# A change to a kernel

A Trainium2 kernel in Tile for eight cores. Each change is traced through the code before it is run; then its result is given, and at the end why.

## The inputs

From the reference program:

~~~python
kernel_name = 'mk_decoder_postln_d1_seqx_r8_10b8e0'
~~~

The reference program's inputs, by name, type and shape, before any split over the cores:

~~~text
x: bfloat16 [16, 128, 256]
ctx_512: bfloat16 [16, 128, 64]
L0_attn_W_in: bfloat16 [9248, 256]
L0_attn_conv_w: bfloat16 [512, 1, 4]
L0_attn_conv_b: bfloat16 [512]
L0_attn_A_log: bfloat16 [32]
L0_attn_D_param: bfloat16 [512]
L0_attn_dt_bias: bfloat16 [32]
L0_attn_W_out: bfloat16 [256, 512]
L0_ffn_gate: bfloat16 [8, 256]
L0_ffn_expert_bias: bfloat16 [8]
L0_ffn_w1: bfloat16 [8, 128, 256]
L0_ffn_w2: bfloat16 [8, 256, 128]
L0_ffn_w3: bfloat16 [8, 128, 256]
L0_ffn_shared_w1: bfloat16 [128, 256]
L0_ffn_shared_w2: bfloat16 [256, 128]
L0_ffn_shared_w3: bfloat16 [128, 256]
~~~

## The kernel

This version passes the check below.

~~~python
import numpy as np
import ml_dtypes
import concourse.bass as bass
import concourse.tile as tile
from concourse import mybir
BF = mybir.dt.bfloat16
F32 = mybir.dt.float32
ACTF = mybir.ActivationFunctionType
ALU = mybir.AluOpType
AX = mybir.AxisListType
ALL8 = ("core_a", "core_b", "hbm")
GROUPS = [list(range(8))]
BIG = -30000.0
def input_shard_spec():
    return {
        "L0_attn_conv_w": (ALL8, None, None),
        "L0_attn_conv_b": (ALL8,),
        "L0_attn_A_log": (ALL8,),
        "L0_attn_D_param": (ALL8,),
        "L0_attn_dt_bias": (ALL8,),
    }
def _bf(a):
    return np.ascontiguousarray(np.asarray(a, dtype=np.float32).astype(ml_dtypes.bfloat16))
def _constants():
    k = np.arange(128)
    ident = np.eye(128)
    decl = np.zeros((128, 128))
    decl[:64, :64] = np.eye(64)
    decl[:64, 64:] = np.eye(64)
    for a in range(2):
        decl[64 + 3 * a : 67 + 3 * a, 64 * a : 64 * a + 64] = 1
    decr = np.zeros((128, 2, 192))
    kk, ll = np.meshgrid(np.arange(64), np.arange(64), indexing="ij")
    m = np.where(ll < kk, BIG, 0.0)
    decr[:64, :, 0:64] = m[:, None, :]
    decr[:64, :, 64:128] = m[:, None, :]
    for p in range(2):
        for s in range(3):
            decr[70 + 2 * s + p, p, 64:192] = -1
            decr[76 + 2 * s + p, p, 0:64] = -1
    g = (k // 8) % 4
    maskq = (g[:, None] == np.arange(4)[None, :]).astype(np.float32)
    nsel = -((k % 32)[:, None] == np.arange(4)[None, :]).astype(np.float32)
    nsel = np.repeat(nsel[:, :, None], 128, axis=2).reshape(128, 512)
    big = np.concatenate([4 * ident, decl, decr.reshape(128, 384), maskq, nsel], axis=1)
    tri = (k[:, None] <= k[None, :]).astype(np.float32)
    tri = np.ascontiguousarray(np.concatenate([tri[:, 64:128], tri], axis=1))
    return _bf(ident), _bf(big), tri
def kernel(tc, ins, outs):
    nc = tc.nc
    out = outs[0]
    x = ins["x"]
    W = ins["L0_attn_W_in"]
    cid, cbig, ctri = _constants()
    d_id = nc.inline_tensor(cid, "c_id")
    d_big = nc.inline_tensor(cbig, "c_big")
    d_tri = nc.inline_tensor(ctri, "c_tri")
    NCB = cbig.shape[1]
    scr = nc.dram_tensor("scr", [3, 64, 192], BF)
    from contextlib import ExitStack
    with ExitStack() as es:
        P = es.enter_context(tc.sbuf_pool(name="persist", bufs=1))
        WK = es.enter_context(tc.sbuf_pool(name="work", bufs=2))
        PPH = es.enter_context(tc.psum_pool(name="pph", bufs=4))
        PSY = es.enter_context(tc.psum_pool(name="psy", bufs=1))
        PTL = es.enter_context(tc.psum_pool(name="ptl", bufs=3))
        def mk(pool, nm):
            def f(dt=F32):
                return pool.tile([128, 512 if dt == F32 else 1024], dt, name=nm, tag=nm)
            return f
        pph, ptl = mk(PPH, "phps"), mk(PTL, "tlps")
        cnt = [0]
        mode = ["alt"]
        def evac(o, i):
            cnt[0] += 1
            act = {"alt": cnt[0] % 2 == 1, "act": True, "dve": False, "act2": cnt[0] % 3 != 0}[mode[0]]
            if act:
                nc.scalar.copy(o, i)
            else:
                nc.vector.tensor_copy(o, i)
        idt = P.tile([128, 128], BF, name="idt")
        cst = P.tile([128, NCB], BF, name="cst")
        tri = P.tile([128, 192], F32, name="tri")
        xT = [P.tile([128, 2, 1024], BF, name=f"xT{h}") for h in range(2)]
        wB = P.tile([128, 4, 256], BF, name="wB")
        wC = P.tile([128, 4, 256], BF, name="wC")
        wv = P.tile([64, 256], BF, name="wv")
        wg = P.tile([68, 256], BF, name="wg")
        xown = P.tile([128, 2, 256], BF, name="xown")
        ctx = P.tile([128, 2, 64], BF, name="ctx")
        cw = P.tile([128, 4], BF, name="cw")
        dcol = P.tile([128, 1], BF, name="dcol")
        cbL = P.tile([128, 128], BF, name="cbL")
        ones = P.tile([128, 512], BF, name="ones")
        dtb = P.tile([128, 4], BF, name="dtb")
        alog = P.tile([128, 4], BF, name="alog")
        ebias = P.tile([128, 8], BF, name="ebias")
        gn = P.tile([8, 256], BF, name="gn")
        woT = P.tile([128, 4, 256], BF, name="woT")
        w1T = P.tile([128, 2, 1152], BF, name="w1T")
        w3T = P.tile([128, 2, 1152], BF, name="w3T")
        w2T = P.tile([128, 9, 256], BF, name="w2T")
        nc.gpsimd.dma_start(idt[:], d_id[:, :])
        pid = nc.scalar.partition_id()
        xf = x.rearrange("b l d -> (b l) d")
        T = nc.sync.dma_start_transpose
        T(xT[0][:], xf[0:1024, :])
        nc.scalar.dma_start(
            wC[:], W[bass.ds(pid * 512 + 5120, 512), :].rearrange("(h n) d -> n h d", h=4)
        )
        nc.scalar.dma_start(
            wB[:], W[bass.ds(pid * 512 + 1024, 512), :].rearrange("(h n) d -> n h d", h=4)
        )
        nc.scalar.dma_start(wg[0:64, :], W[bass.ds(pid * 64 + 512, 64), :])
        nc.scalar.dma_start(wg[64:68, :], W[bass.ds(pid * 4 + 9216, 4), :])
        nc.scalar.dma_start(wv[:], W[bass.ds(pid * 64, 64), :])
        spid = nc.sync.partition_id()
        for t in range(2):
            nc.sync.dma_start(xown[:, t, :], x[bass.ds(spid + 8 * t, 1), :, :].rearrange("o l d -> (o l) d"))
            nc.sync.dma_start(
                ctx[:, t, :], ins["ctx_512"][bass.ds(spid + 8 * t, 1), :, :].rearrange("o l d -> (o l) d")
            )
        T(xT[1][:], xf[1024:2048, :])
        T(w1T[:, :, 0:1024], ins["L0_ffn_w1"].rearrange("e h d -> (e h) d"))
        T(w1T[:, :, 1024:1152], ins["L0_ffn_shared_w1"][:, :])
        T(w3T[:, :, 0:1024], ins["L0_ffn_w3"].rearrange("e h d -> (e h) d"))
        T(w3T[:, :, 1024:1152], ins["L0_ffn_shared_w3"][:, :])
        T(w2T[:, 0:8, :].rearrange("h e d -> h (e d)"), ins["L0_ffn_w2"].rearrange("e d h -> (e d) h"))
        T(w2T[:, 8, :], ins["L0_ffn_shared_w2"][:, :])
        T(woT[:], ins["L0_attn_W_out"][:, :])
        nc.gpsimd.dma_start(cst[:], d_big[:, :])
        nc.gpsimd.dma_start(dtb[:], ins["L0_attn_dt_bias"][:].unsqueeze(0).to_broadcast([128, 4]))
        nc.gpsimd.dma_start(alog[:], ins["L0_attn_A_log"][:].unsqueeze(0).to_broadcast([128, 4]))
        nc.gpsimd.dma_start(tri[:], d_tri[:, :])
        cwd = ins["L0_attn_conv_w"].rearrange("c o k -> c (o k)")
        dpd = ins["L0_attn_D_param"][:].unsqueeze(1)
        cbd = ins["L0_attn_conv_b"][:].unsqueeze(0)
        nc.vector.memset(cbL[:], 0.0)
        nc.vector.memset(ones[:], 1.0)
        mhalf = P.tile([128, 1], F32, name="mhalf")
        nc.vector.memset(mhalf[:], -0.5)
        nc.gpsimd.dma_start(cw[:], cwd.unsqueeze(0).to_broadcast([2, 64, 4]))
        nc.gpsimd.dma_start(dcol[:], dpd.unsqueeze(0).to_broadcast([2, 64, 1]))
        nc.gpsimd.dma_start(cbL[0:1, :], cbd.unsqueeze(1).to_broadcast([1, 2, 64]))
        nc.scalar.preload_act_table_set("natural_log_exp_and_others")
        idn = idt[:]
        id4 = cst[:, 0:128]
        decl_c = cst[:, 128:256]
        decr_c = cst[:, 256:640].rearrange("k (p l) -> k p l", p=2)
        maskq = cst[:, 640:644]
        nsel = cst[:, 644:1156].rearrange("k (g t) -> k g t", g=4)
        decL = P.tile([128, 16, 2, 64], BF, name="decL")
        decR = P.tile([128, 2, 16, 192], BF, name="decR")
        Mt = [P.tile([128, 2, 256], BF, name=f"Mt{i}") for i in range(4)]
        for m in Mt:
            nc.vector.memset(m[:, :, 0:64], 0.0)
        V1 = [P.tile([128, 8, 2, 32], BF, name=f"V1_{h}") for h in range(2)]
        V2 = [P.tile([128, 8, 2, 32], BF, name=f"V2_{h}") for h in range(2)]
        vT = [P.tile([128, 4, 131], BF, name=f"vT{h}") for h in range(2)]
        for h in range(2):
            nc.vector.memset(V1[h][:], 0.0)
            nc.vector.memset(V2[h][:], 0.0)
            nc.vector.memset(vT[h][:, :, 0:3], 0.0)
        nc.gpsimd.tensor_copy(
            decL[0:82].rearrange("k i a m -> k i (a m)"),
            decl_c[0:82].unsqueeze(1).to_broadcast([82, 16, 128]),
        )
        for p in range(2):
            nc.gpsimd.tensor_copy(
                decR[0:82, p], decr_c[0:82, p].unsqueeze(1).to_broadcast([82, 16, 192])
            )
        nA = P.tile([128, 4], F32, name="nA")
        nc.scalar.activation(nA[:], alog[:], ACTF.Exp)
        nc.vector.tensor_scalar(nA[:], nA[:], -1.0, None, ALU.mult)
        dg = P.tile([128, 4, 128], BF, name="dg")
        DD = P.tile([128, 128], BF, name="DD")
        WT = P.tile([128, 2, 8, 128], BF, name="WT")
        WvT = P.tile([128, 2, 64], BF, name="WvT")
        WgT = P.tile([128, 2, 68], BF, name="WgT")
        def wtrans():
            for c, src in ((1, wC), (0, wB)):
                pt = pph(BF)
                for kt in range(2):
                    for hd in range(4):
                        q = (kt * 4 + hd) * 128
                        nc.tensor.transpose(pt[:, q : q + 128], src[:, hd, kt * 128 : kt * 128 + 128], idn)
                pv = pt[:].rearrange("p (k h n) -> p k h n", k=2, h=4)
                if c:
                    nc.vector.tensor_copy(WT[:, :, 4:8, :], pv)
                else:
                    nc.scalar.copy(WT[:, :, 0:4, :], pv)
            pt = ptl(BF)
            ptv = pt[:, 0:128].rearrange("p (k c) -> p k c", k=2)
            for kt in range(2):
                nc.tensor.transpose(ptv[:, kt, :], wv[:, kt * 128 : kt * 128 + 128], idn[0:64, 0:64])
            nc.vector.tensor_copy(WvT[:], ptv)
        def wgtrans():
            pt = ptl(BF)
            ptv = pt[:, 0:136].rearrange("p (k c) -> p k c", k=2)
            for kt in range(2):
                nc.tensor.transpose(ptv[:, kt, :], wg[:, kt * 128 : kt * 128 + 128], idn[0:68, 0:68])
            nc.vector.tensor_copy(WgT[:], ptv)
        graw = P.tile([128, 16, 64], BF, name="graw")
        dts = P.tile([128, 16, 4], F32, name="dts")
        def gates(g):
            gp = ptl()
            gpv = gp[:].rearrange("p (i c) -> p i c", i=4)
            for i in range(4):
                for kt in range(2):
                    o = (4 * (g % 2) + i) * 128
                    nc.tensor.matmul(
                        gpv[:, i, 0:68], xT[g // 2][:, kt, o : o + 128], WgT[:, kt, :],
                        start=(kt == 0), stop=(kt == 1),
                    )
            nc.vector.tensor_tensor(
                dts[:, 4 * g : 4 * g + 4, :], gpv[:, :, 64:68],
                dtb[:].unsqueeze(1).to_broadcast([128, 4, 4]), ALU.add,
            )
            nc.scalar.copy(graw[:, 4 * g : 4 * g + 4, :], gpv[:, :, 0:64])
        softd = {}
        sp = P.tile([128, 64], F32, name="sp")
        ld = P.tile([128, 2, 16, 2], F32, name="ld")
        S = P.tile([64, 3, 192], BF, name="S")
        r1 = P.tile([64, 192], F32, name="r1")
        def softplus():
            dtf = dts[:].rearrange("p s h -> p (s h)")
            nc.vector.scalar_tensor_tensor(sp[:], dtf, -1.0, dtf, ALU.mult, ALU.min)
            nc.scalar.activation(sp[:], sp[:], ACTF.Exp)
            softd["ln"] = nc.scalar.activation(sp[:], sp[:], ACTF.Ln, bias=1.0)
            yield 1
            nc.vector.scalar_tensor_tensor(sp[:], dtf, 0.0, sp[:], ALU.max, ALU.add)
            nc.vector.tensor_tensor(
                ld[:].rearrange("t p i a -> t i p a"),
                sp[:].rearrange("t (i p a) -> t i p a", p=2, a=2),
                nA[:].rearrange("t (p a) -> t p a", p=2).unsqueeze(1).to_broadcast([128, 16, 2, 2]),
                ALU.mult,
            )
            yield 1
        def cumsum():
            cp = ptl()
            nc.tensor.matmul(
                cp[0:64, 0:192], ld[:].rearrange("t p i a -> t (p i a)"), tri[:], start=True, stop=True
            )
            nc.vector.tensor_copy(S[:, 0, :], cp[0:64, 0:192])
            nc.vector.tensor_tensor(r1[:], cp[0:64, 0:192], S[:, 0, :], ALU.subtract)
            nc.vector.tensor_copy(S[:, 1, :], r1[:])
            nc.vector.tensor_tensor(r1[:], r1[:], S[:, 1, :], ALU.subtract)
            nc.vector.tensor_copy(S[:, 2, :], r1[:])
            nc.gpsimd.dma_start(scr.rearrange("s q l -> q s l"), S[:])
            sL = scr.rearrange("s (p r) l -> (s p) r l", p=2)
            sR = scr.rearrange("s (q a) l -> a s q l", a=2)
            Rv = decR[:].rearrange("k p i l -> k (p i) l")
            Lv = decL[:].rearrange("k i a m -> k (i a) m")
            for a in range(2):
                nc.sync.dma_start(Rv[64 + 3 * a : 67 + 3 * a], sR[a])
            nc.sync.dma_start(Lv[70:76], sL[:, :, 64:128])
            nc.sync.dma_start(Lv[76:82], sL[:, :, 128:192])
        nc.gpsimd.dma_start(gn[:], ins["L0_ffn_gate"][:, :])
        nc.gpsimd.dma_start(ebias[:], ins["L0_ffn_expert_bias"][:].unsqueeze(0).to_broadcast([128, 8]))
        def diags():
            for k in range(4):
                nc.vector.tensor_scalar(dg[:, k, :], idn, cw[:, k : k + 1], None, ALU.mult)
            nc.vector.tensor_scalar(DD[:], idn, dcol[:], None, ALU.mult)
        bcs = {}
        vss = {}
        def bcproj(g):
            h, q = g // 2, g % 2
            for hd in range(4):
                t = P.tile([128, 2, 512], BF, name=f"bc{g}_{hd}")
                for c in range(2):
                    pb = pph()
                    for kt in range(2):
                        nc.tensor.matmul(
                            pb[:], WT[:, kt, c * 4 + hd, :], xT[h][:, kt, q * 512 : q * 512 + 512],
                            start=(kt == 0), stop=(kt == 1),
                        )
                    evac(t[:, c, :], pb[:])
                bcs[g, hd] = t
                yield 1
        gs = P.tile([128, 16, 64], BF, name="gs")
        gth = P.tile([128, 16, 64], BF, name="gth")
        ysend = [P.tile([128, 8, 64], BF, name=f"ysend{h}") for h in range(2)]
        yrecv = [P.tile([128, 8, 64], BF, name=f"yrecv{h}") for h in range(2)]
        ypsd = {}
        def vconv(h):
            vp = pph()
            for q in range(2):
                for kt in range(2):
                    nc.tensor.matmul(
                        vp[64 * q : 64 * q + 64, :], WvT[:, kt, :],
                        xT[h][:, kt, 512 * q : 512 * q + 512],
                        start=(kt == 0), stop=(kt == 1),
                    )
            yield 1
            nc.scalar.copy(vT[h][:, :, 3:131], vp[:].rearrange("p (i t) -> p i t", i=4))
            cv = pph()
            nc.tensor.matmul(cv[:], cbL[:], ones[:], start=True, stop=False)
            for k in range(4):
                nc.tensor.matmul(
                    cv[:], dg[:, k, :], vT[h][:, :, k : k + 128], start=False, stop=(k == 3)
                )
            yield 1
            vth = WK.tile([128, 512], BF, name="vth")
            vs = vss[h] = P.tile([128, 4, 128], BF, name=f"vs{h}")
            nc.scalar.activation(vth[:], cv[:], ACTF.Tanh, scale=0.5)
            nc.vector.scalar_tensor_tensor(
                vs[:].rearrange("p i t -> p (i t)"), vth[:], 1.0, cv[:], ALU.add, ALU.mult
            )
            yield 1
            vtp = pph(BF)
            for i in range(4):
                nc.tensor.transpose(vtp[:, i * 128 : i * 128 + 128], vs[:, i, :], idn)
            vv = vtp[:, 0:512].rearrange("p (i q r a c) -> p a q i r c", i=4, q=2, r=2, a=2)
            for q in range(2):
                sl = slice(4 * q, 4 * q + 4)
                nc.scalar.copy(V1[h][0:64, sl, :, 0:16], vv[0:64, 0, q])
                nc.vector.tensor_copy(V1[h][64:128, sl, :, 16:32], vv[0:64, 1, q])
                nc.scalar.copy(V2[h][0:64, sl, :, 0:16], vv[64:128, 0, q])
                nc.vector.tensor_copy(V2[h][64:128, sl, :, 16:32], vv[64:128, 1, q])
        mi = [0]
        def slots(h):
            vs = vss[h]
            yps = PSY.tile([128, 512], F32, name="yps", tag="yps")
            yq = yps[:].rearrange("p (q i c) -> p q i c", q=2, i=4)
            yv = yps[:].rearrange("p (s c) -> p s c", s=8)
            for i in range(4):
                nc.tensor.matmul(
                    yq[:, :, i, :], vs[:, i, :], DD[:], start=(i == 0), stop=False,
                    skip_group_check=True,
                )
            def ymm(sl, M):
                for p in range(2):
                    last = sl == 7 and p == 1
                    nc.tensor.matmul(
                        yv[:, sl, 32 * p : 32 * p + 32], M[:, p, 128:256], V1[h][:, sl, p, :],
                        start=False, stop=False, skip_group_check=True,
                    )
                    nc.tensor.matmul(
                        yv[:, sl, 32 * p : 32 * p + 32], M[:, p, 0:128], V2[h][:, sl, p, :],
                        start=False, stop=last, skip_group_check=True,
                    )
            prev = []
            for n in range(4):
                cur = []
                decs = []
                for sl in (2 * n, 2 * n + 1):
                    slot = 8 * h + sl
                    dp = pph()
                    nc.tensor.matmul(
                        dp[:, 0:384], decL[0:82, slot].rearrange("k a m -> k (a m)"),
                        decR[0:82, :, slot, :], start=True, stop=True,
                    )
                    dec = WK.tile([128, 2, 192], BF, name="dec", bufs=4)
                    nc.scalar.activation(
                        dec[:], dp[:, 0:384].rearrange("p (r l) -> p r l", r=2), ACTF.Exp
                    )
                    decs.append(dec)
                for sl in (2 * n, 2 * n + 1):
                    slot = 8 * h + sl
                    g = slot // 4
                    o = 128 * (slot % 4)
                    cb = pph()
                    for p in range(2):
                        for a in range(2):
                            b = bcs[g, 2 * p + a]
                            ps = slice(64 * a, 64 * a + 64)
                            nc.tensor.matmul(
                                cb[ps, p * 192 : p * 192 + 64], b[:, 0, o + 64 : o + 128],
                                b[:, 1, o + 64 : o + 128], start=True, stop=True,
                            )
                            nc.tensor.matmul(
                                cb[ps, p * 192 + 64 : p * 192 + 192], b[:, 0, o : o + 64],
                                b[:, 1, o : o + 128], start=True, stop=True,
                            )
                    M = Mt[mi[0] % 4]
                    mi[0] += 1
                    nc.vector.tensor_tensor(
                        M[:, :, 64:256], cb[:, 0:384].rearrange("p (r l) -> p r l", r=2),
                        decs[sl - 2 * n][:], ALU.mult,
                    )
                    cur.append((sl, M))
                for a in prev:
                    ymm(*a)
                prev = cur
                if n == 1:
                    hs = slice(8 * h, 8 * h + 8)
                    nc.scalar.activation(gth[:, hs], graw[:, hs], ACTF.Tanh, scale=0.5)
                    nc.vector.scalar_tensor_tensor(
                        gs[:, hs], gth[:, hs], 1.0, graw[:, hs], ALU.add, ALU.mult
                    )
                yield 1
            for a in prev:
                ymm(*a)
            nc.vector.tensor_tensor(ysend[h][:], yv, gs[:, 8 * h : 8 * h + 8, :], ALU.mult)
        def a2a(h):
            with tc.collective(replica_groups=GROUPS, shared_outs=[yrecv[h][:]], sems=1) as cc:
                (rs,) = cc.sems
                inc = cc.remote_dma_broadcast_einops(
                    yrecv[h][:], ysend[h][:], remote_sem=rs, rearrange="R p S c -> S p R c"
                )
                cc.wait_inc(rs, inc, acquire=[yrecv[h][:]])
        mrep = [P.tile([128, 2, 4, 32], BF, name=f"mrep{t}") for t in range(2)]
        for t in range(2):
            nc.gpsimd.memset(mrep[t][:], 0.0)
        def layernorm(src, dst, eps):
            st = WK.tile([128, 6], F32, name="st")
            mv = WK.tile([128, 2], F32, name="mv")
            nc.vector.bn_stats(st[:], src)
            nc.vector.bn_aggr(mv[:], st[:])
            nc.vector.tensor_scalar(mv[:, 1:2], mv[:, 1:2], eps, None, ALU.add)
            nc.gpsimd.tensor_tensor(mv[:, 1:2], mv[:, 1:2], mhalf[:], ALU.pow)
            nc.vector.tensor_scalar(dst, src, mv[:, 0:1], mv[:, 1:2], ALU.subtract, ALU.mult)
        ebh = P.tile([128, 8], F32, name="ebh")
        nc.gpsimd.tensor_scalar(ebh[:], ebias[:], 0.5, None, ALU.add)
        osend = [P.tile([128, 256], BF, name=f"osend{h}") for h in range(2)]
        oall = [P.tile([128, 8, 256], BF, name=f"oall{h}") for h in range(2)]
        def tail(t, ps, ps2):
            yT = WK.tile([128, 4, 128], BF, name="yT")
            yr = yrecv[t][:].rearrange("p s c -> p (s c)")
            ap_ = ps()
            nc.tensor.matmul(ap_[:, 0:256], id4, xown[:, t, :], start=True, stop=False)
            pt = ps(BF)
            for c in range(4):
                nc.tensor.transpose(pt[:, c * 128 : c * 128 + 128], yr[:, c * 128 : c * 128 + 128], idn)
            nc.scalar.copy(yT[:], pt[:, 0:512].rearrange("p (c t) -> p c t", c=4))
            yield 1
            for c in range(4):
                nc.tensor.matmul(ap_[:, 0:256], yT[:, c, :], woT[:, c, :], start=False, stop=(c == 3))
            x1 = WK.tile([128, 256], BF, name="x1")
            layernorm(ap_[:, 0:256], x1[:], 16e-5)
            yield 2
            pt = ps(BF)
            for i in range(2):
                nc.tensor.transpose(pt[:, i * 128 : i * 128 + 128], x1[:, i * 128 : i * 128 + 128], idn)
            qT = WK.tile([128, 2, 128], BF, name="qT")
            nc.scalar.copy(qT[:], pt[:, 0:256].rearrange("p (i t) -> p i t", i=2))
            yield 1
            ex = WK.tile([128, 32, 128], BF, name="ex")
            def fwd(i, j):
                pb = ps()
                r = slice(32 * j, 32 * j + 32)
                nc.tensor.matmul(
                    pb[:], qT[r, i, :], kblk[r, t, i].rearrange("p g t -> p (g t)"),
                    start=True, stop=True,
                )
                nc.vector.tensor_reduce(
                    mrep[t][:, i, j, 0:4], pb[:].rearrange("p (h t) -> p h t", h=4), AX.X, ALU.max
                )
            def mtr(i):
                pt = ps(BF)
                nc.tensor.transpose(pt[:, 0:128], mrep[t][:, i].rearrange("p j h -> p (j h)"), idn)
                nc.vector.tensor_copy(mT[:, t, i], pt[:, 0:128])
            def bwd(i, js):
                pbs = [ps() for _ in js]
                for g in range(4):
                    for j, pb in zip(js, pbs):
                        r = slice(32 * j, 32 * j + 32)
                        nc.tensor.matmul(
                            pb[:, g * 128 : g * 128 + 128], kblk[r, t, i, g], qT[r, i, :],
                            start=(g == 0), stop=False, skip_group_check=True,
                        )
                for g in range(4):
                    for j, pb in zip(js, pbs):
                        r = slice(32 * j, 32 * j + 32)
                        nc.tensor.matmul(
                            pb[:, g * 128 : g * 128 + 128], nsel[r, g], mT[r, t, i],
                            start=False, stop=(g == 3), skip_group_check=True,
                        )
                for j, pb in zip(js, pbs):
                    k0 = 4 * (4 * i + j)
                    nc.scalar.activation(
                        ex[:, k0 : k0 + 4, :], pb[:].rearrange("p (h t) -> p h t", h=4), ACTF.Exp,
                        scale=float(8 ** -0.5),
                    )
            with tc.If(flag[0] > 0):
                for i in range(2):
                    for j in range(4):
                        fwd(i, j)
                    mtr(i)
            for i in range(2):
                for jj in range(2):
                    bwd(i, (2 * jj, 2 * jj + 1))
                    yield 2
            if t:
                nc.scalar.preload_act_table_set("silu_and_others")
            av = ps()
            avv = av[:, 0:288].rearrange("p (h d) -> p h d", h=32)
            for hh_ in range(32):
                nc.tensor.matmul(
                    avv[:, hh_, :], ex[:, hh_, :], vaug[:, t, hh_ // 4, :], start=True, stop=True
                )
            yield 1
            rc = WK.tile([128, 32], F32, name="rc")
            nc.vector.reciprocal(rc[:].unsqueeze(2), avv[:, :, 8:9])
            xp = WK.tile([128, 256], F32, name="xp")
            nc.vector.tensor_tensor(
                xp[:].rearrange("p (h d) -> p h d", h=32), avv[:, :, 0:8],
                rc[:].unsqueeze(2).to_broadcast([128, 32, 8]), ALU.mult,
            )
            nc.vector.tensor_tensor(xp[:], xp[:], x1[:], ALU.add)
            x2 = WK.tile([128, 256], BF, name="x2")
            layernorm(xp[:], x2[:], 1e-5)
            yield 3
            pt = ps(BF)
            for i in range(2):
                nc.tensor.transpose(pt[:, i * 128 : i * 128 + 128], x2[:, i * 128 : i * 128 + 128], idn)
            x2T = WK.tile([128, 2, 128], BF, name="x2T")
            nc.scalar.copy(x2T[:], pt[:, 0:256].rearrange("p (i t) -> p i t", i=2))
            yield 1
            groups = [(8,), (0, 1), (2, 3), (4, 5), (6, 7)]
            hh = WK.tile([128, 9, 128], BF, name="hh")
            sl = WK.tile([128, 9, 128], BF, name="sl")
            hT = WK.tile([128, 9, 128], BF, name="hT")
            mms = {}
            opd = []
            def mm(k):
                e0, n = groups[k][0], 128 * len(groups[k])
                pb = mms[k] = ps()
                for c, wT in enumerate((w1T, w3T)):
                    for kt in range(2):
                        nc.tensor.matmul(
                            pb[:, 256 * c : 256 * c + n], x2T[:, kt, :],
                            wT[:, kt, e0 * 128 : e0 * 128 + n], start=(kt == 0), stop=(kt == 1),
                        )
            def glu(k):
                pb = mms[k]
                for q, e in enumerate(groups[k]):
                    nc.scalar.activation(
                        sl[:, e, :], pb[:, q * 128 : q * 128 + 128],
                        ACTF.Silu if t else ACTF.Tanh,
                        scale=s1[:, e : e + 1] if e < 8 else (1.0 if t else 0.5),
                    )
                e0, n = groups[k][0], 128 * len(groups[k])
                src = sl[:, e0 : e0 + len(groups[k]), :].rearrange("p e n -> p (e n)")
                if t == 0:
                    g1 = WK.tile([128, 256], F32, name="g1")
                    nc.vector.scalar_tensor_tensor(
                        g1[:, 0:n], src, 1.0, pb[:, 0:n], ALU.add, ALU.mult
                    )
                    src = g1
                for q, e in enumerate(groups[k]):
                    b_ = pb[:, 256 + q * 128 : 256 + q * 128 + 128]
                    sv = src[:, q * 128 : q * 128 + 128]
                    if e < 8:
                        nc.vector.scalar_tensor_tensor(
                            hh[:, e, :], sv, (s1 if t else s2)[:, e : e + 1], b_, ALU.mult, ALU.mult
                        )
                    elif t:
                        nc.vector.tensor_tensor(hh[:, e, :], sv, b_, ALU.mult)
                    else:
                        nc.vector.scalar_tensor_tensor(hh[:, e, :], sv, 0.5, b_, ALU.mult, ALU.mult)
            def tr(k):
                pt = ps2(BF)
                for q, e in enumerate(groups[k]):
                    nc.tensor.transpose(pt[:, q * 128 : q * 128 + 128], hh[:, e, :], idn)
                e0, ne = groups[k][0], len(groups[k])
                (nc.scalar.copy if k % 2 else nc.vector.tensor_copy)(
                    hT[:, e0 : e0 + ne, :], pt[:, 0 : ne * 128].rearrange("p (e n) -> p e n", e=ne)
                )
            def w2mm(k):
                if not opd:
                    opd.append(ps2())
                    nc.tensor.matmul(opd[0][:, 0:256], idn, x2[:], start=True, stop=False)
                for e in groups[k]:
                    nc.tensor.matmul(
                        opd[0][:, 0:256], hT[:, e, :], w2T[:, e, :], start=False, stop=(e == 7)
                    )
            gp = ps2()
            for kt in range(2):
                nc.tensor.matmul(gp[:, 0:8], x2T[:, kt, :], gT[:, kt, :], start=(kt == 0), stop=(kt == 1))
            mm(0)
            mm(1)
            sg = WK.tile([128, 8], F32, name="sg")
            sb = WK.tile([128, 8], F32, name="sb")
            m8 = WK.tile([128, 8], F32, name="m8")
            s1 = WK.tile([128, 8], F32, name="s1")
            s2 = WK.tile([128, 8], F32, name="s2")
            nc.scalar.activation(sg[:], gp[:, 0:8], ACTF.Tanh, scale=0.5)
            nc.vector.scalar_tensor_tensor(sb[:], sg[:], 0.5, ebh[:], ALU.mult, ALU.add)
            nc.vector.max(m8[:], sb[:])
            nc.vector.tensor_scalar(s2[:], sb[:], m8[:, 1:2], 0.5 if t else 0.25, ALU.is_ge, ALU.mult)
            nc.vector.scalar_tensor_tensor(s1[:], sg[:], 1.0, s2[:], ALU.add, ALU.mult)
            if t:
                mm(2)
                mm(3)
            else:
                nc.vector.scalar_tensor_tensor(s2[:], s1[:], 2.0, s1[:], ALU.mult, ALU.mult)
            yield 1
            glu(0)
            glu(1)
            yield 1
            for k in range(5):
                tr(k)
                if t and k:
                    w2mm(k - 1)
                nxt = k + 4 if t else k + 2
                if nxt < 5:
                    mm(nxt)
                if k + 2 < 5:
                    glu(k + 2)
                yield 1
            if t:
                w2mm(4)
            else:
                for k in range(5):
                    w2mm(k)
            op_ = opd[0]
            yield 1
            layernorm(op_[:, 0:256], osend[t][:], 1e-5)
            with tc.collective(replica_groups=GROUPS, shared_outs=[oall[t][:]], sems=1) as cc:
                (rs,) = cc.sems
                inc = cc.remote_dma_broadcast_einops(
                    oall[t][:], osend[t][:], remote_sem=rs, repeat="R p c -> S p R c"
                )
                cc.wait_inc(rs, inc, acquire=[oall[t][:]])
            nc.sync.dma_start(out.rearrange("(t r) l d -> t l r d", t=2)[t], oall[t][:])
        gT = P.tile([128, 2, 8], BF, name="gT")
        krep = P.tile([128, 2, 2, 128], BF, name="krep")
        kblk = P.tile([128, 2, 2, 4, 128], BF, name="kblk")
        vaug = P.tile([128, 2, 8, 9], BF, name="vaug")
        crep = P.tile([128, 2, 8, 4, 8], BF, name="crep")
        csq = P.tile([128, 2, 64], F32, name="csq")
        cn = P.tile([128, 16], F32, name="cn")
        cm = P.tile([128, 1], BF, name="cm")
        cx = P.tile([1, 1], F32, name="cx")
        cf = P.tile([1, 1], mybir.dt.int32, name="cf")
        flag = [None]
        mT = P.tile([128, 2, 2, 128], BF, name="mT")
        def prep():
            yield 1
            pt = ptl(BF)
            for kt in range(2):
                nc.tensor.transpose(pt[:, kt * 8 : kt * 8 + 8], gn[:, kt * 128 : kt * 128 + 128], idn[0:8, 0:8])
            nc.vector.tensor_copy(gT[:], pt[:, 0:16].rearrange("p (k e) -> p k e", k=2))
            nc.gpsimd.memset(vaug[:], 1.0)
            nc.gpsimd.memset(mT[:], 0.0)
            nc.gpsimd.tensor_tensor(csq[:], ctx[:], ctx[:], ALU.mult)
            nc.vector.tensor_reduce(
                cn[:], csq[:].rearrange("p t (k d) -> p (t k) d", k=8), AX.X, ALU.add
            )
            nc.vector.tensor_reduce(cm[:], cn[:], AX.X, ALU.max)
            yield 1
            pt = ptl(BF)
            nc.tensor.transpose(pt[0:1, 0:128], cm[:], idn)
            nc.vector.tensor_reduce(cx[:], pt[0:1, 0:128], AX.X, ALU.max)
            nc.vector.tensor_scalar(cf[:], cx[:], 185.0, None, ALU.is_gt)
            flag[0] = nc.values_load(
                cf[0:1, 0:1], engines=(mybir.EngineType.PE, mybir.EngineType.DVE), min_val=0, max_val=1,
                skip_runtime_bounds_check_because="the flag is 0 or 1",
            )
            for t in range(2):
                c8 = ctx[:, t, :].rearrange("p (k d) -> p k d", k=8)
                nc.gpsimd.tensor_copy(vaug[:, t, :, 0:8], c8)
                for gg in range(4):
                    nc.gpsimd.tensor_copy(crep[:, t, :, gg, :], c8)
                yield 1
                pt = ptl(BF)
                for i in range(2):
                    nc.tensor.transpose(
                        pt[:, i * 128 : i * 128 + 128],
                        crep[:, t, 4 * i : 4 * i + 4].rearrange("p k g d -> p (k g d)"), idn,
                    )
                nc.scalar.copy(krep[:, t], pt[:, 0:256].rearrange("p (i t) -> p i t", i=2))
                for i in range(2):
                    nc.gpsimd.tensor_tensor(
                        kblk[:, t, i], krep[:, t, i].unsqueeze(1).to_broadcast([128, 4, 128]),
                        maskq.unsqueeze(2).to_broadcast([128, 4, 128]), ALU.mult,
                    )
        def run(g, n=10**9):
            for _ in range(n):
                if next(g, 0) == 0:
                    return False
            return True
        def chain(*gs_):
            for g in gs_:
                yield from g
        def weave(main, side):
            main = chain(main)
            for w in side:
                for _ in range(w):
                    if not run(main, 1):
                        return
            run(main)
        with tc.manual_schedule(
            engines={mybir.EngineType.PE, mybir.EngineType.Activation, mybir.EngineType.DVE}
        ):
            wm = ptl()
            for _ in range(9):
                nc.tensor.matmul(wm[:], ones[:, 0:128], ones[:], start=True, stop=True)
            wtrans()
            wgtrans()
            gates(0)
            gates(1)
            diags()
            m = chain(bcproj(0), bcproj(1))
            v = chain(vconv(0))
            s_ = softplus()
            run(m, 2)
            gates(2)
            gates(3)
            run(s_, 1)
            run(m, 1)
            run(s_, 1)
            mode[0] = "act"
            run(m, 1)
            cumsum()
            run(m, 1)
            mode[0] = "alt"
            run(v, 1)
            while run(m, 1):
                run(v, 1)
            run(v)
        with tc.manual_schedule(
            engines={mybir.EngineType.PE, mybir.EngineType.Activation, mybir.EngineType.DVE}
        ):
            s0 = slots(0)
            p = prep()
            run(s0, 1)
            run(p, 1)
            run(s0, 1)
            run(p)
            for h in range(2):
                nc.gpsimd.tensor_copy(yrecv[h][:, 0, 0:2], Mt[3][:, 0, 254:256])
                nc.gpsimd.tensor_copy(yrecv[h][:, 0, 0:1], w1T[:, 0, 1151:1152])
                nc.gpsimd.tensor_copy(yrecv[h][:, 0, 0:2], w3T[:, 0, 1150:1152])
                nc.gpsimd.tensor_copy(yrecv[h][:, 0, 0:2], w2T[:, 8, 0:2])
                nc.gpsimd.tensor_copy(yrecv[h][:, 0, 0:2], woT[:, 0, 0:2])
            run(s0)
            a2a(0)
            t0 = chain(tail(0, ptl, ptl))
            m = chain(bcproj(2), bcproj(3), vconv(1), slots(1))
            mode[0] = "act2"
            run(m, 3)
            weave(m, t0)
            mode[0] = "alt"
            a2a(1)
            run(t0, 2)
            t1 = chain(tail(1, pph, ptl))
            for _ in range(9):
                run(t1, 1)
                run(t0, 1)
            run(t0)
            run(t1)
~~~

## The check

Each version is built for the chip and then run in the instruction-level simulator with its race detector on. The run must end, and the outputs must be finite and agree with the reference within bounds. A version can fail by a data race, a semaphore race, a deadlock, NaN or inf, wrong values, a read of memory that it has not written, or a refusal by the build. The simulator fills memory that was never written with NaN and refuses most reads of bytes that still belong to an earlier tile. Tile gives a tile its slot at its first write; tiles of one tag take their slots in the order in which the code first writes them, while other ready work may be reordered; a deadlock over slots is found when the kernel is built.

## Change 1, to the kernel above

~~~diff
--- before.py
+++ after.py
@@ -42,17 +42,19 @@
     maskq = (g[:, None] == np.arange(4)[None, :]).astype(np.float32)
     nsel = -((k % 32)[:, None] == np.arange(4)[None, :]).astype(np.float32)
     nsel = np.repeat(nsel[:, :, None], 128, axis=2).reshape(128, 512)
-    big = np.concatenate([4 * ident, decl, decr.reshape(128, 384), maskq, nsel], axis=1)
+    dec = np.concatenate([decl, decr.reshape(128, 384)], axis=1)[:82]
+    big = np.concatenate([4 * ident, maskq, nsel], axis=1)
     tri = (k[:, None] <= k[None, :]).astype(np.float32)
     tri = np.ascontiguousarray(np.concatenate([tri[:, 64:128], tri], axis=1))
-    return _bf(ident), _bf(big), tri
+    return _bf(ident), _bf(dec), _bf(big), tri
 def kernel(tc, ins, outs):
     nc = tc.nc
     out = outs[0]
     x = ins["x"]
     W = ins["L0_attn_W_in"]
-    cid, cbig, ctri = _constants()
+    cid, cdec, cbig, ctri = _constants()
     d_id = nc.inline_tensor(cid, "c_id")
+    d_dec = nc.inline_tensor(cdec, "c_dec")
     d_big = nc.inline_tensor(cbig, "c_big")
     d_tri = nc.inline_tensor(ctri, "c_tri")
     NCB = cbig.shape[1]
@@ -80,6 +82,7 @@
                 nc.vector.tensor_copy(o, i)
         idt = P.tile([128, 128], BF, name="idt")
         cst = P.tile([128, NCB], BF, name="cst")
+        cdc = P.tile([82, 512], BF, name="cdc")
         tri = P.tile([128, 192], F32, name="tri")
         xT = [P.tile([128, 2, 1024], BF, name=f"xT{h}") for h in range(2)]
         wB = P.tile([128, 4, 256], BF, name="wB")
@@ -102,25 +105,25 @@
         w2T = P.tile([128, 9, 256], BF, name="w2T")
         nc.gpsimd.dma_start(idt[:], d_id[:, :])
         pid = nc.scalar.partition_id()
+        spid = nc.sync.partition_id()
         xf = x.rearrange("b l d -> (b l) d")
         T = nc.sync.dma_start_transpose
-        T(xT[0][:], xf[0:1024, :])
         nc.scalar.dma_start(
             wC[:], W[bass.ds(pid * 512 + 5120, 512), :].rearrange("(h n) d -> n h d", h=4)
         )
+        T(xT[0][:], xf[0:1024, :])
         nc.scalar.dma_start(
             wB[:], W[bass.ds(pid * 512 + 1024, 512), :].rearrange("(h n) d -> n h d", h=4)
         )
         nc.scalar.dma_start(wg[0:64, :], W[bass.ds(pid * 64 + 512, 64), :])
         nc.scalar.dma_start(wg[64:68, :], W[bass.ds(pid * 4 + 9216, 4), :])
         nc.scalar.dma_start(wv[:], W[bass.ds(pid * 64, 64), :])
-        spid = nc.sync.partition_id()
+        T(xT[1][:], xf[1024:2048, :])
         for t in range(2):
-            nc.sync.dma_start(xown[:, t, :], x[bass.ds(spid + 8 * t, 1), :, :].rearrange("o l d -> (o l) d"))
             nc.sync.dma_start(
                 ctx[:, t, :], ins["ctx_512"][bass.ds(spid + 8 * t, 1), :, :].rearrange("o l d -> (o l) d")
             )
-        T(xT[1][:], xf[1024:2048, :])
+            nc.sync.dma_start(xown[:, t, :], x[bass.ds(spid + 8 * t, 1), :, :].rearrange("o l d -> (o l) d"))
         T(w1T[:, :, 0:1024], ins["L0_ffn_w1"].rearrange("e h d -> (e h) d"))
         T(w1T[:, :, 1024:1152], ins["L0_ffn_shared_w1"][:, :])
         T(w3T[:, :, 0:1024], ins["L0_ffn_w3"].rearrange("e h d -> (e h) d"))
@@ -128,7 +131,7 @@
         T(w2T[:, 0:8, :].rearrange("h e d -> h (e d)"), ins["L0_ffn_w2"].rearrange("e d h -> (e d) h"))
         T(w2T[:, 8, :], ins["L0_ffn_shared_w2"][:, :])
         T(woT[:], ins["L0_attn_W_out"][:, :])
-        nc.gpsimd.dma_start(cst[:], d_big[:, :])
+        nc.gpsimd.dma_start(cdc[:], d_dec[:, :])
         nc.gpsimd.dma_start(dtb[:], ins["L0_attn_dt_bias"][:].unsqueeze(0).to_broadcast([128, 4]))
         nc.gpsimd.dma_start(alog[:], ins["L0_attn_A_log"][:].unsqueeze(0).to_broadcast([128, 4]))
         nc.gpsimd.dma_start(tri[:], d_tri[:, :])
@@ -142,13 +145,16 @@
         nc.gpsimd.dma_start(cw[:], cwd.unsqueeze(0).to_broadcast([2, 64, 4]))
         nc.gpsimd.dma_start(dcol[:], dpd.unsqueeze(0).to_broadcast([2, 64, 1]))
         nc.gpsimd.dma_start(cbL[0:1, :], cbd.unsqueeze(1).to_broadcast([1, 2, 64]))
+        nc.gpsimd.dma_start(gn[:], ins["L0_ffn_gate"][:, :])
+        nc.gpsimd.dma_start(ebias[:], ins["L0_ffn_expert_bias"][:].unsqueeze(0).to_broadcast([128, 8]))
+        nc.gpsimd.dma_start(cst[:], d_big[:, :])
         nc.scalar.preload_act_table_set("natural_log_exp_and_others")
         idn = idt[:]
         id4 = cst[:, 0:128]
-        decl_c = cst[:, 128:256]
-        decr_c = cst[:, 256:640].rearrange("k (p l) -> k p l", p=2)
-        maskq = cst[:, 640:644]
-        nsel = cst[:, 644:1156].rearrange("k (g t) -> k g t", g=4)
+        decl_c = cdc[:, 0:128]
+        decr_c = cdc[:, 128:512].rearrange("k (p l) -> k p l", p=2)
+        maskq = cst[:, 128:132]
+        nsel = cst[:, 132:644].rearrange("k (g t) -> k g t", g=4)
         decL = P.tile([128, 16, 2, 64], BF, name="decL")
         decR = P.tile([128, 2, 16, 192], BF, name="decR")
         Mt = [P.tile([128, 2, 256], BF, name=f"Mt{i}") for i in range(4)]
@@ -163,11 +169,11 @@
             nc.vector.memset(vT[h][:, :, 0:3], 0.0)
         nc.gpsimd.tensor_copy(
             decL[0:82].rearrange("k i a m -> k i (a m)"),
-            decl_c[0:82].unsqueeze(1).to_broadcast([82, 16, 128]),
+            decl_c.unsqueeze(1).to_broadcast([82, 16, 128]),
         )
         for p in range(2):
-            nc.gpsimd.tensor_copy(
-                decR[0:82, p], decr_c[0:82, p].unsqueeze(1).to_broadcast([82, 16, 192])
+            nc.vector.tensor_copy(
+                decR[0:82, p], decr_c[:, p].unsqueeze(1).to_broadcast([82, 16, 192])
             )
         nA = P.tile([128, 4], F32, name="nA")
         nc.scalar.activation(nA[:], alog[:], ACTF.Exp)
@@ -255,8 +261,6 @@
                 nc.sync.dma_start(Rv[64 + 3 * a : 67 + 3 * a], sR[a])
             nc.sync.dma_start(Lv[70:76], sL[:, :, 64:128])
             nc.sync.dma_start(Lv[76:82], sL[:, :, 128:192])
-        nc.gpsimd.dma_start(gn[:], ins["L0_ffn_gate"][:, :])
-        nc.gpsimd.dma_start(ebias[:], ins["L0_ffn_expert_bias"][:].unsqueeze(0).to_broadcast([128, 8]))
         def diags():
             for k in range(4):
                 nc.vector.tensor_scalar(dg[:, k, :], idn, cw[:, k : k + 1], None, ALU.mult)
@@ -319,15 +323,9 @@
                 nc.vector.tensor_copy(V2[h][64:128, sl, :, 16:32], vv[64:128, 1, q])
         mi = [0]
         def slots(h):
-            vs = vss[h]
             yps = PSY.tile([128, 512], F32, name="yps", tag="yps")
             yq = yps[:].rearrange("p (q i c) -> p q i c", q=2, i=4)
             yv = yps[:].rearrange("p (s c) -> p s c", s=8)
-            for i in range(4):
-                nc.tensor.matmul(
-                    yq[:, :, i, :], vs[:, i, :], DD[:], start=(i == 0), stop=False,
-                    skip_group_check=True,
-                )
             def ymm(sl, M):
                 for p in range(2):
                     last = sl == 7 and p == 1
@@ -379,6 +377,12 @@
                         decs[sl - 2 * n][:], ALU.mult,
                     )
                     cur.append((sl, M))
+                if n == 1:
+                    for i in range(4):
+                        nc.tensor.matmul(
+                            yq[:, :, i, :], vss[h][:, i, :], DD[:], start=(i == 0), stop=False,
+                            skip_group_check=True,
+                        )
                 for a in prev:
                     ymm(*a)
                 prev = cur
@@ -411,7 +415,6 @@
             nc.gpsimd.tensor_tensor(mv[:, 1:2], mv[:, 1:2], mhalf[:], ALU.pow)
             nc.vector.tensor_scalar(dst, src, mv[:, 0:1], mv[:, 1:2], ALU.subtract, ALU.mult)
         ebh = P.tile([128, 8], F32, name="ebh")
-        nc.gpsimd.tensor_scalar(ebh[:], ebias[:], 0.5, None, ALU.add)
         osend = [P.tile([128, 256], BF, name=f"osend{h}") for h in range(2)]
         oall = [P.tile([128, 8, 256], BF, name=f"oall{h}") for h in range(2)]
         def tail(t, ps, ps2):
@@ -627,45 +630,52 @@
         flag = [None]
         mT = P.tile([128, 2, 2, 128], BF, name="mT")
         def prep():
+            nc.gpsimd.memset(vaug[:], 1.0)
+            nc.gpsimd.memset(mT[:], 0.0)
+            for t in range(2):
+                c8 = ctx[:, t, :].rearrange("p (k d) -> p k d", k=8)
+                for gg in range(4):
+                    nc.gpsimd.tensor_copy(crep[:, t, :, gg, :], c8)
+                nc.gpsimd.tensor_copy(vaug[:, t, :, 0:8], c8)
+            nc.gpsimd.tensor_tensor(csq[:], ctx[:], ctx[:], ALU.mult)
+            nc.gpsimd.tensor_scalar(ebh[:], ebias[:], 0.5, None, ALU.add)
             yield 1
             pt = ptl(BF)
             for kt in range(2):
                 nc.tensor.transpose(pt[:, kt * 8 : kt * 8 + 8], gn[:, kt * 128 : kt * 128 + 128], idn[0:8, 0:8])
             nc.vector.tensor_copy(gT[:], pt[:, 0:16].rearrange("p (k e) -> p k e", k=2))
-            nc.gpsimd.memset(vaug[:], 1.0)
-            nc.gpsimd.memset(mT[:], 0.0)
-            nc.gpsimd.tensor_tensor(csq[:], ctx[:], ctx[:], ALU.mult)
-            nc.vector.tensor_reduce(
-                cn[:], csq[:].rearrange("p t (k d) -> p (t k) d", k=8), AX.X, ALU.add
-            )
-            nc.vector.tensor_reduce(cm[:], cn[:], AX.X, ALU.max)
-            yield 1
-            pt = ptl(BF)
-            nc.tensor.transpose(pt[0:1, 0:128], cm[:], idn)
-            nc.vector.tensor_reduce(cx[:], pt[0:1, 0:128], AX.X, ALU.max)
-            nc.vector.tensor_scalar(cf[:], cx[:], 185.0, None, ALU.is_gt)
-            flag[0] = nc.values_load(
-                cf[0:1, 0:1], engines=(mybir.EngineType.PE, mybir.EngineType.DVE), min_val=0, max_val=1,
-                skip_runtime_bounds_check_because="the flag is 0 or 1",
-            )
+            yield 1
             for t in range(2):
-                c8 = ctx[:, t, :].rearrange("p (k d) -> p k d", k=8)
-                nc.gpsimd.tensor_copy(vaug[:, t, :, 0:8], c8)
-                for gg in range(4):
-                    nc.gpsimd.tensor_copy(crep[:, t, :, gg, :], c8)
-                yield 1
                 pt = ptl(BF)
                 for i in range(2):
                     nc.tensor.transpose(
                         pt[:, i * 128 : i * 128 + 128],
                         crep[:, t, 4 * i : 4 * i + 4].rearrange("p k g d -> p (k g d)"), idn,
                     )
-                nc.scalar.copy(krep[:, t], pt[:, 0:256].rearrange("p (i t) -> p i t", i=2))
+                nc.vector.tensor_copy(krep[:, t], pt[:, 0:256].rearrange("p (i t) -> p i t", i=2))
+                yield 1
+            nc.vector.tensor_reduce(
+                cn[:], csq[:].rearrange("p t (k d) -> p (t k) d", k=8), AX.X, ALU.add
+            )
+            nc.vector.tensor_reduce(cm[:], cn[:], AX.X, ALU.max)
+            yield 1
+            pt = ptl(BF)
+            nc.tensor.transpose(pt[0:1, 0:128], cm[:], idn)
+            nc.vector.tensor_reduce(cx[:], pt[0:1, 0:128], AX.X, ALU.max)
+            nc.vector.tensor_scalar(cf[:], cx[:], 185.0, None, ALU.is_gt)
+            yield 1
+        def kblks():
+            for t in range(2):
                 for i in range(2):
                     nc.gpsimd.tensor_tensor(
                         kblk[:, t, i], krep[:, t, i].unsqueeze(1).to_broadcast([128, 4, 128]),
                         maskq.unsqueeze(2).to_broadcast([128, 4, 128]), ALU.mult,
                     )
+        def loadflag():
+            flag[0] = nc.values_load(
+                cf[0:1, 0:1], engines=(mybir.EngineType.PE, mybir.EngineType.DVE), min_val=0, max_val=1,
+                skip_runtime_bounds_check_because="the flag is 0 or 1",
+            )
         def run(g, n=10**9):
             for _ in range(n):
                 if next(g, 0) == 0:
@@ -693,49 +703,66 @@
             gates(1)
             diags()
             m = chain(bcproj(0), bcproj(1))
-            v = chain(vconv(0))
+            v = vconv(0)
             s_ = softplus()
-            run(m, 2)
+            p = prep()
+            run(m, 1)
             gates(2)
             gates(3)
             run(s_, 1)
             run(m, 1)
             run(s_, 1)
-            mode[0] = "act"
-            run(m, 1)
+            run(p, 1)
+            run(m, 1)
+            run(v, 1)
             cumsum()
             run(m, 1)
-            mode[0] = "alt"
             run(v, 1)
-            while run(m, 1):
-                run(v, 1)
+            run(p, 1)
+            run(m, 1)
+            run(v, 1)
+            run(p, 1)
+            run(m, 1)
+            run(p, 1)
             run(v)
+            run(m, 1)
+            run(p, 1)
+            run(m, 1)
+            run(p)
+            kblks()
         with tc.manual_schedule(
             engines={mybir.EngineType.PE, mybir.EngineType.Activation, mybir.EngineType.DVE}
         ):
-            s0 = slots(0)
-            p = prep()
-            run(s0, 1)
-            run(p, 1)
-            run(s0, 1)
-            run(p)
             for h in range(2):
                 nc.gpsimd.tensor_copy(yrecv[h][:, 0, 0:2], Mt[3][:, 0, 254:256])
                 nc.gpsimd.tensor_copy(yrecv[h][:, 0, 0:1], w1T[:, 0, 1151:1152])
                 nc.gpsimd.tensor_copy(yrecv[h][:, 0, 0:2], w3T[:, 0, 1150:1152])
                 nc.gpsimd.tensor_copy(yrecv[h][:, 0, 0:2], w2T[:, 8, 0:2])
                 nc.gpsimd.tensor_copy(yrecv[h][:, 0, 0:2], woT[:, 0, 0:2])
+            s0 = slots(0)
+            run(s0, 4)
             run(s0)
             a2a(0)
             t0 = chain(tail(0, ptl, ptl))
-            m = chain(bcproj(2), bcproj(3), vconv(1), slots(1))
+            m2, v1, s1_ = chain(bcproj(2), bcproj(3)), vconv(1), slots(1)
+            def mix():
+                for k in range(8):
+                    yield from (next(m2) for _ in range(1))
+                    if k in (2, 4, 5):
+                        next(v1)
+                        yield 1
+                yield from v1
+                yield from s1_
+            m = mix()
             mode[0] = "act2"
-            run(m, 3)
+            run(m, 1)
+            loadflag()
+            run(m, 2)
             weave(m, t0)
             mode[0] = "alt"
             a2a(1)
-            run(t0, 2)
             t1 = chain(tail(1, pph, ptl))
+            run(t1, 2)
             for _ in range(9):
                 run(t1, 1)
                 run(t0, 1)
~~~

### Trace

1. Hunks in order.
- `_constants`: `decl` and `decr` move to a new [82,512] array `dec`; `big` shrinks to 128+4+512=644 columns.
- New `d_dec` and SBUF tile `cdc` [82,512] bf16, 1 KiB per partition; `cst` shrinks by 1 KiB.
- Loads of `wC`, `xT`, `ctx`, `xown` reordered; `spid` taken earlier.
- `cdc` is loaded in the old place of `cst`; the `gn`, `ebias` and `cst` loads move; new slices of `cst` and `cdc`.
- The `decR` fill moves from GpSimd to VectorE.
- The `DD` matmuls into `yps` move into loop trip `n == 1`.
- `ebh` moves into `prep`; `prep` is reordered; `kblks` and `loadflag` are split off.
- The first schedule is rewoven and now holds `prep`.
- In the second schedule the five `yrecv` copies move ahead of `slots(0)`; `mix()` is new; `run(t1, 2)` replaces `run(t0, 2)`.

2. Constants. `id4` is 0:128, `maskq` 128:132, `nsel` 132:644, matching `[4 * ident, maskq, nsel]`. `decl_c = cdc[:, 0:128]` and `decr_c = cdc[:, 128:512]` match `[decl, decr]`. The highest nonzero row of `decr` is 76+2·2+1=81, inside `[:82]`. The broadcasts [82,16,128] and [82,16,192] fit. A bf16 SBUF-to-SBUF copy from partition 0 is legal on VectorE. It is traced before the DMAs of `cumsum` that overwrite rows 64:70 of `decR`.

3. Loads. `spid` is defined before its first use. All transposes remain on `nc.sync`, a single stream. `gn`, `ebias` and `cst` are now traced ahead of `prep`, `kblks` and `tail`, their readers.

4. `yps`. At n=0 `prev` is empty, so no `ymm` runs. At n=1 the four `DD` matmuls come first, with `start=(i == 0)`; then `ymm` runs for slots 0 and 1. The Trainium skill (PSUM — Partial Sum Buffer) states that a first matmul clears the written-bits of the bank and that later ones overwrite where the bit is clear. So i=1..3 overwrite their columns and `ymm` accumulates on them. `vss[h]` is set in `vconv(h)`, which has finished by then for both h.

5. `prep`. `crep`, `vaug`, `csq` and `ebh` are written in the first segment from `ctx` and `ebias`. `memset(vaug)` precedes the copy into `0:8`. `krep` is now evacuated from bf16 PSUM by VectorE, which may read PSUM. There are six yields. The schedule calls `run(p, 1)` five times (GpSimd part, `gT`, t=0, t=1, `cm`), then `run(p)` writes `cf`. `kblks()` follows with `krep` complete.

6. First schedule, `m`. It has 8 yields, and `run(m, 1)` appears 8 times, so `bcs[0,*]` and `bcs[1,*]` are all traced.
`pph` has 4 slots. After the two tiles of `wtrans` come the m pairs. `vp` is written at v1, then m4 takes two tiles, then v2 reads `vp` and writes `cv`: at most 4 live. m5 takes two more, and its first tile reuses a slot whose readers are already traced. v3 reads `cv`. `vtp` is read inside `run(v)`. No slot cycle forms. `dg` comes from `diags()`, traced before v2. `ld` is written at the second `run(s_, 1)`, before `cumsum()`.

7. The `yrecv` copies. The line is `nc.gpsimd.tensor_copy(yrecv[h][:, 0, 0:2], Mt[3][:, 0, 254:256])`. Who has written `Mt[3][:, 0, 254:256]` before it?
The writers of `Mt` are two:
- `nc.vector.memset(m[:, :, 0:64], 0.0)`, columns 0:64 only.
- `nc.vector.tensor_tensor(M[:, :, 64:256], ...)` in `slots`, with `M = Mt[mi[0] % 4]`.

For h=0, n=0 writes `Mt[0]` and `Mt[1]`; n=1 writes `Mt[2]` and `Mt[3]`. In the old order two `run(s0, 1)` calls traced n=0 and n=1 before the copies, so `Mt[3]` columns 64:256 were written.
In the new order the copies are the first lines of the second schedule, and `s0 = slots(0)` is created after them. `slots` is not called in the first schedule. Dependencies follow trace order, so the write at n=1 now waits for the read. The copy therefore reads 2 bf16 elements on each of 128 partitions of `Mt[3]` that nothing has written, on every schedule.

8. Do those bytes reach an output? The next copies write `yrecv[h][:, 0, 0:1]` from `w1T` and `0:2` from `w3T`, `w2T` and `woT`, all of them loaded. The collective then fills the whole of `yrecv[h]`. Any NaN is overwritten, so the fault lies in the read itself and not in a value. `Mt[3]` sits in `persist`, with distinct names and no earlier owner visible, so the bytes are never-written memory and not an earlier tile's. Whether the simulator refuses such a read or only returns NaN for it, the Trainium skill does not say. The check does list a read of memory the kernel has not written as a failure.

9. `mix()`. `next(m2)` runs for k=0..7, the 8 yields of `bcproj(2)` and `bcproj(3)`. `next(v1)` runs at k=2, 4 and 5, the three yields of `vconv`. `yield from v1` traces the transposes.
`vp` is written after k=2. k=3 and k=4 take four `pph` tiles before `nc.scalar.copy(vT[h]..., vp)` is traced at v2. Number them a, b, c, d after `vp`. With 4 slots, `vp` holds one. The tiles a, b, c, d rotate through the other three, each freed by its own `evac`. If slots are handed out from a free pool, d takes the slot of a and no cycle forms. If they rotated strictly, d would need the slot of `vp`, whose reader sits behind d on the in-order engines. Tile gives a slot at the first write, and under strict rotation a deadlock is possible but not shown. `cv` is held across k=5 only, two tiles.

10. `loadflag()` runs after `run(m, 1)` and before `weave`, so `flag[0]` is set when `tail(0)` reaches `tc.If`. `cf` was written in the first schedule.

11. `weave` ends when `main` is exhausted. `mix` yields 8+3+4=15 times; 3 are consumed beforehand and 12 remain. `t0` yields 1,2,1,2,2,2,2 for a sum of 12, then 1 at `av`, where `main` ends and traces `ysend[1]`. So `t0` stands after the `av` matmuls, holding `av` in `ptl`. `run(t1, 2)` uses only `pph` and traces a layernorm. The bufs=2 tags `x1`, `yT`, `qT` and `ex` have two users each. `t1` reaches the `silu_and_others` preload after its own Exp calls, and `t0` uses only Tanh from there on. `t0` holds up to 3 `ptl` tiles while `t1` first touches `ptl` at `gp`, later in the loop. This is a second, smaller slot risk.

12. Weighing. The read of `Mt[3][:, 0, 254:256]` before any write is certain on every schedule and comes at the start of the second schedule. The slot pressure in steps 9 and 11 would show at build time but is only possible. The version should fail by a read of unwritten memory. A pass remains conceivable if that read only yields NaN that is then overwritten.

Verdict before the run: it reads memory that it has not written, or goes out of bounds (chance of passing: 20 in 100).

### Result

The version read memory that it had not written, or went out of bounds.

~~~text
concourse.bass_interp.WorkerFailure: Worker process crashed during simulation: 1 (exit code 1), 2 (exit code 1), 3 (exit code 1), 4 (exit code 1), 5 (exit code 1), 6 (exit code 1), 7 (exit code 1), 8 (exit code 1)
Worker 1 raised RuntimeError: Attempt to read data for sbuf tensor Mt3_176 (id: 36) accessed memory that's uninitialized
(The other workers' errors are in this exception's `raised`, and on stderr.)
~~~

## Trying a fix

Step 7 found this fault: the uninitialized sbuf tensor `Mt3_176` of the message is `Mt[3]`, read at columns 254:256 before `slots(0)` is traced. Moving the copy group between `run(s0, 4)` and `run(s0)` supplies that write and keeps the group's dependencies.

~~~diff
--- before.py
+++ after.py
@@ -734,4 +734,6 @@
             engines={mybir.EngineType.PE, mybir.EngineType.Activation, mybir.EngineType.DVE}
         ):
+            s0 = slots(0)
+            run(s0, 4)
             for h in range(2):
                 nc.gpsimd.tensor_copy(yrecv[h][:, 0, 0:2], Mt[3][:, 0, 254:256])
@@ -740,6 +742,4 @@
                 nc.gpsimd.tensor_copy(yrecv[h][:, 0, 0:2], w2T[:, 8, 0:2])
                 nc.gpsimd.tensor_copy(yrecv[h][:, 0, 0:2], woT[:, 0, 0:2])
-            s0 = slots(0)
-            run(s0, 4)
             run(s0)
             a2a(0)
~~~

Four trips of `slots(0)` write `Mt[3]` at slots 3 and 7, so the copy has a written source. Both copy groups still precede `a2a(0)` and `a2a(1)`. `slots(1)` must wait for the reads, but those need only finished weight loads, so no cycle appears. The slot pressure of `mix()` and of the interleaved tails remains; counted by free slots, it fits. A hidden second fault is the main risk. Chance of passing: 88 in 100.

The patched version passed the check.

The pass confirms that the read now has a writer; it was not run on a chip. The patch cures the fault but gives up the copies' early place: they wait for slot 7's product, though two trips would write `Mt[3]`. The forecast's "those need only finished weight loads" is wrong: the `Mt[3]` copy also needs that product. No run tested the other hunks alone.

## Why change 1 failed

The rule comes from the check: a copy's read of never-written SBUF memory is refused, even when the result is overwritten later. The first `memset` covers only columns 0:64, so columns 64:256 have their only writer in `slots`. The same copy stands in the original kernel, protected by two `run(s0, 1)` calls that traced n=0 and n=1 first.

On a chip the stale values would not reach an output: the later copies, ending with `woT[:, 0, 0:2]`, overwrite `yrecv[h][:, 0, 0:2]`, and the collective's pushes from the eight cores' `ysend[h]` then fill all of `yrecv[h]`. Only the checker objects to this read (not run on a chip).

The trace in hindsight. Step 7 decided it, by listing the writers of `Mt[3]` and placing the copy before `slots(0)`. The result settles the doubt of step 8: the simulator refuses the read outright and does not merely return NaN. It also settles the slot doubts of steps 9 and 11: the failing version was built and reached simulation, so the build found no slot deadlock, and the patched version passes with `mix()` and `run(t1, 2)` unchanged. Step 9 left open how slots are handed out between two cases, and called the deadlock possible but not shown.

To carry over. When a reschedule moves a small ordering copy earlier, check that the exact columns it reads have a writer traced before it; a memset of part of the tile does not cover the rest, and the checker refuses the read even if its result is overwritten.
